# A change to a kernel

A Trainium2 kernel in Tile. Each change is traced through the code before it is run; then its result is given, and at the end why.

## The inputs

The reference program's inputs, by name, type and shape:

~~~text
x: float32 [4096, 64]
adj: float32 [4096, 4096]
L0_gnn_weight: float32 [64, 64]
L0_gnn_bias: float32 [64]
L1_gnn_W: float32 [64, 64]
L1_gnn_b: float32 [64]
L1_gnn_scale: float32 []
L1_gnn_Wq: float32 [64, 64]
L1_gnn_bq: float32 [64]
L1_gnn_scale_q: float32 []
L1_gnn_Wk: float32 [64, 64]
L1_gnn_bk: float32 [64]
L1_gnn_scale_k: float32 []
L1_gnn_att_bias: float32 []
L1_gnn_att_scale: float32 []
L2_gnn_W1: float32 [64, 64]
L2_gnn_wih1: float32 [192, 64]
L2_gnn_whh1: float32 [192, 64]
L2_gnn_bih1: float32 [192]
L2_gnn_bhh1: float32 [192]
L2_gnn_W2: float32 [64, 64]
L2_gnn_wih2: float32 [192, 64]
L2_gnn_whh2: float32 [192, 64]
L2_gnn_bih2: float32 [192]
L2_gnn_bhh2: float32 [192]
L3_gnn_W: float32 [64, 64]
~~~

## The kernel

This version passes the check below. Parts that the changes do not touch are left out, as marked.

~~~python
import math
from contextlib import ExitStack
import concourse.bass as bass
import concourse.tile as tile
from concourse import mybir
from concourse.masks import make_identity
from concourse._compat import with_exitstack
F32 = mybir.dt.float32
BF16 = mybir.dt.bfloat16
I32 = mybir.dt.int32
AF = mybir.ActivationFunctionType
ALU = mybir.AluOpType
AX = mybir.AxisListType
I16 = mybir.dt.int16
F8 = mybir.dt.float8e4
P = 128
D = 64
NH = 2
CW = 512
# ... lines 20 to 30 left out
def general_kernel(ctx: ExitStack, tc: tile.TileContext, t: dict, out: bass.AP):
    nc = tc.nc
    adjT = t["adjT"]
    N = adjT.shape[0]
    NB = N // P
# ... lines 36 to 38 left out
    const = ctx.enter_context(tc.tile_pool(name="const", bufs=1))
    keep = ctx.enter_context(tc.tile_pool(name="keep", bufs=1))
    adjp = ctx.enter_context(tc.tile_pool(name="adj", bufs=2))
# ... lines 42 to 45 left out
    accp = ctx.enter_context(tc.tile_pool(name="acc", bufs=1, space=bass.MemoryType.PSUM))
# ... lines 47 to 49 left out
    def load(name, shape, src):
        w = const.tile(shape, F32, name=name)
        nc.scalar.dma_start(w, src)
        return w
    def load_aug(name, w_src, b_src):
        w = const.tile([D + 1, w_src.shape[1]], F32, name=name)
        nc.scalar.dma_start(w[:D, :], w_src)
        nc.scalar.dma_start(w[D:D + 1, :], b_src)
        return w
    def load_scalar(name):
        s = t[name]
# ... lines 61 to 67 stand in the diff
        X.append(xh)
    ident = const.tile([P, P], F32, name="ident")
    make_identity(nc, ident)
    w0 = load("w0", [D, D], t["L0_w"])
    b0 = load("b0", [D, 1], t["L0_b"])
    w1 = load_aug("w1", t["L1_WT"], t["L1_b"])
# ... lines 74 to 80 left out
    w3 = load("w3", [D, D], t["L3_w"])
# ... lines 82 to 88 left out
    att_mul = const.tile([P, 1], F32, name="att_mul")
    nc.vector.reciprocal(att_mul, att_scale)
    nc.vector.tensor_scalar(att_mul, att_mul, 2.0, None, op0=ALU.mult)
    att_add = const.tile([P, 1], F32, name="att_add")
# ... lines 93 to 96 left out
    after = const.tile([P, P], F32, name="after")
    nc.vector.tensor_scalar(after, diff, 0.0, None, op0=ALU.is_gt)
# ... lines 99 to 106 left out
    def stat(name="st"):
        return small.tile([P, HB], F32, tag="st", name=name)
    def rows(s, w=D):
        return bcast(s[:, :, None], [P, HB, w])
    def sumsq(v, w=D):
        sq = nm_tile("sq")
# ... lines 113 to 124 left out
    def relu_ln(xh, dst):
        m = stat("mean")
        nc.vector.tensor_reduce(m, xh, AX.X, ALU.add)
        nc.vector.tensor_scalar(m, m, 1.0 / D, None, op0=ALU.mult)
        xc = nm_tile("xc")
        nc.vector.tensor_tensor(xc, xh, rows(m), ALU.subtract)
        v = sumsq(xc)
        nc.vector.tensor_scalar(v, v, 1.0 / D, LN_EPS, op0=ALU.mult, op1=ALU.add)
        nc.scalar.activation(v, v, AF.Sqrt)
        nc.vector.scalar_tensor_tensor(dst, xc, 0.0, rows(recip(v)), op0=ALU.max, op1=ALU.mult)
# ... lines 135 to 148 left out
    def fm_tile(name="fm", **kw):
        return feat.tile([D + 1, HN], F32, tag=kw.pop("tag", "fm"), name=name, **kw)
    def linear(fm, w, k):
        ps = wkp.tile([P, HB, D], F32, tag="wk", name="ps_l")
# ... lines 153 to 155 left out
    def to_nm(src, rows_in, slot, use):
        per = 1024 // slot
        for g in range(HB // per):
            ps = wkp.tile([P, per, slot], F32, tag="wk", name="ps_n")
            for j in range(per):
                b = g * per + j
                nc.tensor.transpose(ps[:, j, :rows_in], src[:rows_in, b * P:(b + 1) * P],
                                    ident[:rows_in, :rows_in])
            use(g * per, per, ps)
# ... lines 165 to 199 left out
    def evac_copy(m):
        def evac(h, accs):
            agg[h] = feat.tile([D + 2, HN], F32, tag="agg", name="agg", bufs=2)
            if m == D:
                nc.vector.memset(agg[h][D:D + 1, :], 1.0)
            for c in range(NCH):
                cols = slice(c * CW, (c + 1) * CW)
                if c % 2:
                    nc.vector.tensor_copy(agg[h][:m, cols], accs[c])
                else:
                    nc.scalar.activation(agg[h][:m, cols], accs[c], AF.Copy)
        return evac
    S = {}
    def s_tile(layer, h, w=D):
        s = keep.tile([P, HB, D + 2], F32, tag="S", name=f"S{layer}_{h}", bufs=4)
        S[layer, h] = s[:, :, :w]
# ... lines 216 to 218 left out
    def pre0(h):
        hn = nm_tile("h0")
        relu_ln(X[h], hn)
        fm = fm_tile("h0T")
        to_fm(hn, fm)
        nc.vector.tensor_copy(s_tile(0, h), linear(fm, w0, D))
    later = {}
    def weigh0(h, i, pair, s, a):
# ... lines 227 to 230 left out
        for j in (1, 0):
            first = i == 0 and j == 1
# ... lines 233 to 256 left out
        def add(g, n, ps):
            nc.vector.tensor_tensor(X[h][:, g:g + n, :], X[h][:, g:g + n, :], ps, ALU.add)
# ... lines 259 to 261 left out
    def lorentz(fm, w, es, dst, negate_time):
# ... lines 263 to 266 left out
        nc.vector.tensor_scalar(tm, tm, es, 1.1, op0=ALU.mult, op1=ALU.add)
        sq = sumsq(hs[:, :, 1:], D - 1)
# ... lines 269 to 276 left out
    def pre1(h):
        hn = nm_tile("h1")
        relu_ln(X[h], hn)
        fm = fm_tile("h1T")
# ... lines 281 to 314 left out
    def post1(h):
# ... lines 316 to 319 left out
        sq = nm_tile("sq1")
# ... lines 321 to 330 left out
    def source2(h, step, g, gT):
        G[step, h], GT[step, h] = g, gT
        to_fm(g, gT)
        nc.vector.tensor_copy(s_tile(2 + step, h), linear(gT, ggc_w[step][0], D))
# ... lines 335 to 338 left out
    def gates(h, step, dst):
        _, wih, whh = ggc_w[step]
# ... lines 341 to 362 left out
        g = nm_tile("g1", tag="g1", bufs=2)
# ... lines 364 to 375 left out
    def artanh(x):
        xc = stat("xc")
        nc.vector.tensor_scalar(xc, x, ARTANH_BOUND, None, op0=ALU.min)
# ... lines 379 to 381 left out
        nc.vector.scalar_tensor_tensor(q, xc, 1.0, q, op0=ALU.add, op1=ALU.mult)
# ... lines 383 to 390 left out
        nc.vector.scalar_tensor_tensor(p, p, 1.0, xc, op0=ALU.add, op1=ALU.mult)
        low = small.tile([P, HB], I32, tag="low", name="low", bufs=2)
        nc.vector.tensor_scalar(low, xc, 0.25, None, op0=ALU.is_lt)
# ... lines 394 to 402 left out
    def pre3(h):
        hn = nm_tile("h3")
        relu_ln(X[h], hn)
        fm = fm_tile("h3T")
# ... lines 407 to 419 left out
        nc.vector.tensor_scalar(g, g, 2.0, None, op0=ALU.mult)
        s = s_tile(4, h, D + 2)
# ... lines 422 to 428 stand in the diff
        def take(g, n, ps):
            nc.scalar.activation(v[:, g:g + n, :], ps[:, :, :D], AF.Copy)
            nc.vector.tensor_copy(den[:, g:g + n], ps[:, :, D])
            nc.vector.tensor_copy(alpha[:, g:g + n], ps[:, :, D + 1])
        to_nm(agg[h], D + 2, P, take)
        sgn = stat("sgn")
# ... lines 435 to 462 left out
NQ = 4
QB = 8
CB = 4
ST = 6 * CB
W0 = float(2.0 ** 27)
ARTANH_POLY = (0.12665942141368103, 0.14198115009486945, 0.20001985304354072, 0.3333331767428446, 1.0000000001971052)
class Layout:
# ... lines 470 to 478 stand in the diff
    def __init__(self, e, dur, ins, outs, run, kinds=()):
        self.e, self.dur, self.ins, self.outs, self.run, self.kinds = e, dur, ins, outs, run, kinds
def names(*aps):
    return [a.tensor.name for a in aps if isinstance(a, bass.AP)]
class Weave:
    LAG = dict(P=0.4, D=0.08, A=0.08, G=0.1, S=3.0)
    def __init__(self):
        self.t = dict.fromkeys("PDAGS", 0.0)
        self.at, self.used = {}, {}
        self.banks = {1: [0.0] * 4, 2: [0.0] * 2}
        self.kind = {}
        self.work, self.back, self.width = [], [], 2
        self.late = 0.0
        self.quiet = False
        self.dma = 0.0
# ... lines 494 to 496 left out
    def ready(self, e, ins, outs=(), kinds=()):
# ... lines 498 to 502 left out
        for k in set(kinds):
            free = sorted(self.banks[k])
# ... lines 505 to 513 left out
    def take(self, kind, make):
        free = self.banks[kind]
# ... lines 516 to 518 left out
        ps = make()
        self.kind[ps.tensor.name] = kind
        return ps
    def free(self, ps):
        k = ps.tensor.name
        self.banks[self.kind.pop(k)].append(self.used[k][0])
    def land(self, k, dur):
        self.dma = max(self.dma, self.t["P"]) + dur
        self.at[k] = self.dma + 2.4, "S"
    def add(self, gen, back=False):
        piece = [gen, None]
        (self.back if back else self.work).append(piece)
        self.step(piece, None)
    def step(self, piece, result):
# ... lines 533 to 556 left out
    def wait(self, ins, outs):
        until = self.ready("P", ins, outs)
# ... lines 559 to 578 left out
    def force(self, back=False):
# ... lines 580 to 582 left out
    def until(self, key, done):
        while key not in done:
            self.force()
    def finish(self):
        while self.work:
            self.force()
TABLES = {AF.Sigmoid: 0, AF.Tanh: 0, AF.Ln: 1, AF.Exp: 2}
class Engine:
    def __init__(self, weave, e, real, later):
        self.weave, self.e, self.real, self.later = weave, e, real, later
    def cost(self, name, n):
        if self.e == "D":
            return max(0.19, 0.13 + 1.09e-3 * n)
        if self.e == "A":
            return 0.2 + 0.9e-3 * n
        return 0.25 + 2.2e-3 * n
    def __getattr__(self, name):
        fn, w = getattr(self.real, name), self.weave
        def call(*args, **kw):
            outs = names(args[0], kw.get("accum_out"))
            ins = names(*args[1:], *(v for k, v in kw.items() if k != "accum_out"))
            n = max(math.prod(a.shape[1:]) for a in args if isinstance(a, bass.AP))
# ... lines 605 to 607 left out
            def run():
                more = 0.0
                if name == "activation" and args[2] in TABLES:
                    more = 1.3 if w.table != TABLES[args[2]] else 0.0
                    w.table = TABLES[args[2]]
                w.book(self.e, dur + more, ins, outs)
                if name == "dma_start":
                    for k in outs:
                        w.land(k, 1.4 if "whole" in k else 0.8)
                return fn(*args, **kw)
# ... lines 618 to 624 left out
def fast_kernel(ctx: ExitStack, tc: tile.TileContext, t: dict, out: bass.AP, flag: bass.AP):
    nc = tc.nc
    adjT = t["adjT"]
    N = adjT.shape[0]
    NB = N // P
    L = Layout()
    const = ctx.enter_context(tc.tile_pool(name="fconst", bufs=1))
    b1p = ctx.enter_context(tc.tile_pool(name="fb1", bufs=8))
    b2p = ctx.enter_context(tc.tile_pool(name="fb2", bufs=20))
    b4p = ctx.enter_context(tc.tile_pool(name="fb4", bufs=6))
# ... lines 635 to 637 left out
    weave = Weave()
    free = weave.free
    def one(name):
        return weave.take(1, lambda: psp.tile([P, CW], F32, tag="one", name=name, bufs=4))
    def two(name):
        return weave.take(2, lambda: psp.tile([P, 2 * CW], F32, tag="two", name=name, bufs=2))
    def bank(kind, name):
        return one(name) if kind == 1 else two(name)[:, :CW]
    def b2(name, shape=(P, QB, D), dtype=F32):
        return b2p.tile(list(shape), dtype, tag="b2", name=name)
    def stat(name, n):
        return small.tile([P, ST], F32, tag="st", name=name)[:, :n]
    V, S_, G_, Y_ = (Engine(weave, e, real, False) for e, real in
# ... lines 651 to 666 stand in the diff
    ident = const.tile([P, P], F32, name="fident")
    make_identity(nc, ident)
    diff = b2("diff", (P, P))
    nc.gpsimd.iota(diff, pattern=[[-1, P]], base=0, channel_multiplier=1, allow_small_or_imprecise_dtypes=True)
    after = b2("after", (P, P))
    V.tensor_scalar(after, diff, 0.0, None, op0=ALU.is_gt)
    tri = const.tile([P, P], BF16, name="ftri")
    V.scalar_tensor_tensor(tri, ident, -MAX_NEIGH, after, op0=ALU.mult, op1=ALU.add)
# ... lines 675 to 696 stand in the diff
        r = stat("rc", v.shape[1])
        yield DV.reciprocal(r, v)
        return r
    def rsqrt(v):
        n = v.shape[1]
# ... lines 702 to 704 left out
        a, u, z = stat("nt", n), stat("nu", n), stat("ny", n)
# ... lines 706 to 708 left out
        yield DV.scalar_tensor_tensor(y, a, 5.0, y, op0=ALU.add, op1=ALU.mult)
        yield DV.tensor_tensor(a, y, y, ALU.mult)
# ... lines 711 to 722 stand in the diff
    def book_pe(o, lhsT, rhs, passes):
        k, m, n = lhsT.shape[0], math.prod(lhsT.shape[1:]), math.prod(rhs.shape[1:])
# ... lines 725 to 728 left out
        weave.book("P", dur + ((0.18 if passes == 4 else 0.115) if tiled != weave.tiled else 0.0), names(lhsT, rhs), names(o))
        weave.tiled = tiled
    def mm(o, lhsT, rhs, start=True, stop=True):
        weave.wait(names(lhsT, rhs), names(o))
        book_pe(o, lhsT, rhs, 4 if lhsT.dtype == F32 else 1)
        nc.tensor.matmul(o, lhsT, rhs, start=start, stop=stop, skip_group_check=True)
# ... lines 735 to 737 left out
    def PE(ins, run, dur, kinds=()):
        return Op("P", dur, names(*ins), (), run, kinds)
    def like(o, rhs):
        return o if len(rhs.shape) == 2 else o.rearrange("p (j n) -> p j n", n=rhs.shape[2])
    def transpose4(src, kind, dst):
        def run():
            ps = bank(kind, "ps_t")
            for j in range(4):
                turn4(ps[:, j * P:(j + 1) * P], src[:, 2 * j:2 * j + 2, :].rearrange("p t d -> p (t d)"))
            return ps
        ps = yield PE([src], run, 0.6, [kind])
        yield AC.activation(dst, ps, AF.Copy)
        free(ps)
    def linear4(fm, weights, kind):
        def run():
            ps = bank(kind, "ps_l")
            for j in range(4):
                mm(ps[:, j * P:(j + 1) * P], fm[:, j * P:(j + 1) * P], weights)
            return ps
# ... lines 757 to 795 stand in the diff
        def run():
            ps = bank(kind, "ps_n")
            for j in range(4):
                turn4(ps[:, j * P:(j + 1) * P], a[:, j * P:(j + 1) * P])
            return ps
        ps = yield PE([a], run, 0.7, [kind])
        return blocks(ps)
# ... lines 803 to 833 stand in the diff
            if j == 15:
                r = stat("odd", 1)
                yield DV.tensor_reduce(r, odd, AX.X, ALU.add)
                yield DV.tensor_tensor(odds, odds, r, ALU.add)
        def run():
            ps = two("flag_ps")
            mm(ps[:1, :1], odds, ones)
            return ps
# ... lines 842 to 870 stand in the diff
                return
            q, b, w0, w1 = waiting[0]
            if b == NB - 1:
                acc[q] = [one(f"acc{c}") for c in (0, 1)]
            for c in (0, 1):
                add_hm(acc[q], 0, b, c, w0[c], b == NB - 1)
            add_hm(acc[q], 0, b - 1, 0, w1[0], False)
            yield
            add_hm(acc[q], 0, b - 1, 1, w1[1], False)
            for i, wt in enumerate((w0, w1)):
                for c in (0, 1):
                    add_lo(acc[q], 0, b - i, c, wt[c], b - i == 0)
            waiting.pop(0)
# ... lines 884 to 896 stand in the diff
                w0 = turn(q, b)
                weave.draw()
                next(first, None)
                weave.draw()
                w1 = turn(q, b - 1)
                weave.draw()
# ... lines 903 to 916 stand in the diff
            for x in cnt:
                free(x)
        begin1()
        while waiting:
            for _ in sums():
                weave.draw()
    x_spill = {}
# ... lines 924 to 931 stand in the diff
    S1, kT = {}, {}
    def lorentz(hs, e):
        n = len(hs) * QB
        tm, ss = stat("tm", n), stat("ss", n)
        for i, h in enumerate(hs):
            part = slice(i * QB, (i + 1) * QB)
            sq = b2("sq")[:, :, :D - 1]
            yield AC.activation(sq, h[:, :, 1:], AF.Square)
            yield AC.activation(tm[:, part], h[:, :, 0], AF.Sigmoid)
            yield DV.tensor_reduce(ss[:, part], sq, AX.X, ALU.add)
            yield DV.tensor_scalar(tm[:, part], tm[:, part], e[i], 0.1, op0=ALU.mult, op1=ALU.add)
        t2, f = stat("t2", n), stat("f", n)
        yield DV.scalar_tensor_tensor(t2, tm, 2.0, tm, op0=ALU.add, op1=ALU.mult)
# ... lines 945 to 951 left out
    def pre1(q, X):
# ... lines 953 to 956 left out
        fm = b2("h1T", (P, CW))
        yield from transpose4(h, 1, fm)
        hs = b2("hs")
        ps = yield from linear4(fm, w("w1"), 1)
        yield DV.tensor_tensor(hs, blocks(ps), w("b1")[:, None, :].to_broadcast([P, QB, D]), ALU.add)
# ... lines 962 to 965 left out
        fm = b2("hlT", (P, CW))
        yield from transpose4(S1[q], 1, fm)
        hk, hq = b2("hk"), b2("hq")
        for g in range(2):
            def run():
                ps = one("ps_kq")
                for j in range(2):
                    mm(ps[:, j * 2 * P:(j + 1) * 2 * P], fm[:, (2 * g + j) * P:(2 * g + j + 1) * P], w("wkq"))
                return ps
# ... lines 975 to 999 left out
    def weigh(q, i, c):
        kb = kT[i // 4][:, (i % 4) * P:(i % 4 + 1) * P]
        ps = two("score").rearrange("p (j n) -> p j n", j=2)
        for j in range(2):
            half = slice(j * D, (j + 1) * D)
            mm(ps[:, j, :], kb[half, :], qd[q][c][half, :])
        g = b4p.tile([P, 2, CW], F32, tag="b4", name="sig")
        S_.activation(g, ps, AF.Sigmoid, bias=att_add, scale=att_mul)
# ... lines 1008 to 1017 left out
    def stream1():
        acc, behind = [], []
        def add(c, q, i, gs):
            if i == 0:
                acc.append(one(f"acc{c}"))
            for j in range(2):
                b = 2 * i + j
                mm(acc[c][j * D:(j + 1) * D, :], S1[b // QB][:, b % QB, :], gs[c][:, j, :],
                   start=i == 0, stop=i == NB // 2 - 1)
# ... lines 1027 to 1051 left out
    X = {}
    def post1(q, acc, kind):
        a = yield from evac(acc)
        X[q] = b2(f"X{q}")
        yield SY.dma_start(flat(X[q]), x_spill[q])
        sup = b2("sup")
        ps = yield from to_nm(a, kind)
        sq = b2("sq")
        yield AC.activation(sq, ps, AF.Square)
        yield AC.activation(sup, ps, AF.Copy)
        free(ps)
        s = stat("space", QB)
        yield DV.tensor_reduce(s, sq[:, :, 1:], AX.X, ALU.add)
        yield DV.tensor_tensor(s, s, sq[:, :, 0], ALU.subtract)
        a = stat("abs", QB)
        yield DV.tensor_scalar(a, s, -1.0, 1e-8, op0=ALU.mult, op1=ALU.max)
        yield DV.tensor_tensor(s, s, a, ALU.max)
        r = yield from rsqrt(s)
        yield DV.tensor_tensor(sup, sup, rows(r), ALU.mult)
# ... lines 1071 to 1086 stand in the diff
        mx = [b2(f"mx{c}", (P, CW)) for c in (0, 1)]
        xT = b2("xT", (P, CW))
        g = g_spill[step, q]
        Y_.dma_start(mx[0][lo, :], g[lo, :])
        Y_.dma_start(mx[1][hi, :], g[hi, :])
        Y_.dma_start(xT, g)
        state[step, q] = mx, xT
    def sum2(acc, layer, q, bs):
# ... lines 1095 to 1111 left out
    def layer2(step, post):
        layer = 2 + step
        pieces = [range(k * QB, (k + 1) * QB) for k in range(NQ)]
        accs = {}
        for k, bs in enumerate(pieces[:-1]):
            weave.until((layer, k), DONE)
            for q in (0, 1):
                if k == 0:
                    accs[q] = [one(f"acc{c}") for c in (0, 1)]
# ... lines 1121 to 1126 stand in the diff
            for bs in pieces[-1:] if q < 2 else pieces:
                sum2(accs[q], layer, q, bs)
            if step and q == NQ - 1:
                weave.quiet = True
            take2(q, step, accs.pop(q))
            weave.add(post(q))
    def take2(q, step, acc):
        lo, hi = slice(0, D), slice(D, P)
        mx = state[step, q][0]
        mt = b2("mt", (P, CW))
        for c, (own, other) in enumerate(((lo, hi), (hi, lo))):
            S_.activation(mt[other, :], acc[c][own, :], AF.Copy)
# ... lines 1139 to 1149 stand in the diff
            o = ps[0][:, half * CW:(half + 1) * CW]
            for c in (0, 1):
                k = (4 * c + i) * D
                mm(o[lo if c == 0 else hi, :], gw[:, k:k + D], mx[c])
        yield PE(mx, lambda: gate(rz, 0, 0), 0.9, [2, 2])
        yield PE(mx, lambda: gate(ih, 1, 2), 0.9, [2])
        r = b2("r", (P, CW))
        yield AC.activation(r, rz[0][:, :CW], AF.Sigmoid, bias=gate_b[:, 2 * step:2 * step + 1])
        yield PE(mx, lambda: gate(ih, 0, 3), 0.9)
# ... lines 1159 to 1161 left out
        free(ih[0])
        z = b2("z", (P, CW))
        yield AC.activation(z, rz[0][:, CW:], AF.Sigmoid, bias=gate_b[:, 2 * step + 1:2 * step + 2])
        free(rz[0])
        yield AC.activation(r, r, AF.Tanh, bias=gb[:, 2:3])
        yield DV.tensor_tensor(xT, xT, r, ALU.subtract)
        yield DV.tensor_tensor(xT, xT, z, ALU.mult)
        yield DV.tensor_tensor(xT, xT, r, ALU.add)
        return xT
# ... lines 1171 to 1177 stand in the diff
        kind = 1 if q < NQ - 1 else 2
        def run():
            ps = bank(kind, "ps_o")
            for j in range(4):
                turn4(ps[:, j * P:(j + 1) * P], o[:, j * P:(j + 1) * P])
            return ps
        ps = yield PE([o], run, 0.6, [kind])
        yield DV.scalar_tensor_tensor(X[q], blocks(ps), 0.0, X[q], op0=ALU.max, op1=ALU.add)
        free(ps)
        yield from pre3(q, kind)
    def lengths(s):
        yield DV.tensor_scalar(s, s, NORM_EPS2, None, op0=ALU.max)
# ... lines 1190 to 1198 left out
    def artanh2(x, between=()):
        nb = x.shape[1]
        xc = stat("axc", nb)
        yield DV.tensor_scalar(xc, x, ARTANH_BOUND, None, op0=ALU.min)
# ... lines 1203 to 1205 left out
        yield DV.scalar_tensor_tensor(q, xc, 1.0, q, op0=ALU.add, op1=ALU.mult)
# ... lines 1207 to 1209 left out
        yield DV.tensor_scalar(low, xc, 0.25, None, op0=ALU.is_lt)
# ... lines 1211 to 1221 left out
    def pre3(q, kind):
        hn = b2("h3")
        yield from relu_ln(X[q], hn)
        fm = b2("h3T", (P, CW))
        yield from transpose4(hn, kind, fm)
        ps = yield from linear4(fm, w("w3"), kind)
# ... lines 1228 to 1230 left out
        ss = stat("ss", 2 * QB)
        for i, v in enumerate((hn, mx)):
            sq = b2("sq")
# ... lines 1234 to 1240 left out
        yield DV.scalar_tensor_tensor(a, a, 0.5, c, op0=ALU.mult, op1=ALU.mult)
        yield DV.tensor_scalar(a, a, TANH_CLAMP, None, op0=ALU.min)
# ... lines 1243 to 1248 left out
        yield DV.scalar_tensor_tensor(a, a, 2.0, mr, op0=ALU.mult, op1=ALU.mult)
# ... lines 1250 to 1252 left out
        for c in range(2):
            half = slice(c * CB, (c + 1) * CB)
# ... lines 1255 to 1257 left out
            S3[q, c] = b2(f"S3_{q}_{c}", (P, CB, W3), BF16)
            vs.append((v, S3[q, c]))
            nc.gpsimd.memset(S3[q, c][:, :, 3 * e:], 1.0)
        for v, s in vs:
            yield AC.activation(s[:, :, :e], v, AF.Copy)
        for v, s in vs:
            yield DV.tensor_tensor(v, v, s[:, :, :e], ALU.subtract)
        for v, s in vs:
            yield AC.activation(s[:, :, e:2 * e], v, AF.Copy)
# ... lines 1267 to 1273 stand in the diff
            v = [two("acc3")] if place > 1 else [one("acc3") for _ in range(2)]
            dst[u] = lo, [x.rearrange("p (k n) -> p k n", n=256) for x in v]
        start, v = dst[u]
        for d in range(CB):
            o = v[0][:, d, :W3] if len(v) == 1 else v[d // 2][:, d % 2, :W3]
            cols = slice((u % 2) * CW + d * P, (u % 2) * CW + (d + 1) * P)
            for b in range(lo, hi):
                mm(o, A8[u // 2][b // 2][:, b % 2, cols], S3[b // QB, b % QB // CB][:, b % CB, :],
# ... lines 1282 to 1284 left out
    def layer3():
        half = NB // 2
# ... lines 1287 to 1294 left out
        for lo, hi in ((0, 1), (1, 2), (2, 3), (3, 4)):
# ... lines 1296 to 1300 left out
        weave.quiet = False
# ... lines 1302 to 1309 left out
        while weave.back:
# ... lines 1311 to 1314 left out
    group = []
    def summed(u, parts3, alone=False):
        group.append((u, parts3))
# ... lines 1318 to 1324 stand in the diff
        alpha = stat("alpha", CB)
        at = 0
        for ps in dst.pop(u)[1]:
            k = ps.shape[1]
            o = n65[:, at:at + k, :]
            S_.activation(o, ps[:, :, :e], AF.Copy)
            S_.activation(alpha[:, at:at + k], ps[:, :, 3 * e], AF.Copy)
            V.tensor_tensor(o, o, ps[:, :, e:2 * e], ALU.add)
            V.tensor_tensor(o, o, ps[:, :, 2 * e:3 * e], ALU.add)
# ... lines 1334 to 1339 left out
    def post3(parts3):
        nb = CB * len(parts3)
        sgn, den, ss = stat("sgn", nb), stat("den", nb), stat("ss", 2 * nb)
        part = [slice(i * CB, (i + 1) * CB) for i in range(len(parts3))]
        vs = [n65[:, :, :D] for u, (n65, al) in parts3]
        for h, v, (u, (n65, al)) in zip(part, vs, parts3):
# ... lines 1346 to 1348 left out
            sq = b2("sq")
# ... lines 1350 to 1361 left out
        def between():
            yield DV.tensor_tensor(ratio, n[:, nb:], r[:, :nb], ALU.mult)
            for h, v in zip(part, vs):
                yield DV.scalar_tensor_tensor(v, v, 0.0, rows(r[:, nb:][:, h]), op0=ALU.max, op1=ALU.mult)
        a = yield from artanh2(t, between())
        for h, (u, (n65, al)) in zip(part, parts3):
            yield DV.scalar_tensor_tensor(a[:, h], a[:, h], 0.25, al, op0=ALU.mult, op1=ALU.mult)
        yield DV.scalar_tensor_tensor(a, a, ARTANH_MAX, ratio, op0=ALU.min, op1=ALU.mult)
        yield AC.activation(a, a, AF.Tanh)
        for h, v, (u, (n65, al)) in zip(part, vs, parts3):
            yield DV.tensor_tensor(v, v, rows(a[:, h]), ALU.mult)
# ... lines 1373 to 1391 stand in the diff
def pack_consts(given):
    import numpy as np
    L = Layout()
    c = np.zeros((P, L.n), np.float32)
    def put(name, a, r=0, col=0):
        a = np.asarray(a, np.float32)
        s = L.at[name].start + col
        c[r:r + a.shape[0], s:s + a.shape[1]] = a
    def diag(name, a):
        put(name, a)
        put(name, a, D, a.shape[1])
    diag("w0", given("L0_gnn_weight"))
    diag("w1", given("L1_gnn_W").T)
    diag("wkq", np.concatenate([given("L1_gnn_Wk").T, given("L1_gnn_Wq").T], 1))
# ... lines 1406 to 1426 stand in the diff
                put(f"gb{i}", np.concatenate([b, b]).reshape(P, 1), 0, 3 * j + g)
    return c
def kernel(**inputs):
    import numpy as np
    import concourse.bacc as bacc
    from concourse.bass_utils import run_bass_kernel_spmd
    def given(name):
        return np.asarray(inputs[name])
    def row(name):
        return given(name).reshape(1, -1)
# ... lines 1437 to 1443 stand in the diff
        "L1_WkT": transposed("L1_gnn_Wk"), "L1_bk": row("L1_gnn_bk"), "L1_scale_k": row("L1_gnn_scale_k"),
        "L1_att_bias": row("L1_gnn_att_bias"), "L1_att_scale": row("L1_gnn_att_scale"),
        "L3_w": given("L3_gnn_W"),
    }
    for i in (1, 2):
        host[f"L2_W{i}"] = given(f"L2_gnn_W{i}")
        for g in ("ih", "hh"):
            host[f"L2_w{g}{i}T"] = transposed(f"L2_gnn_w{g}{i}")
# ... lines 1452 to 1455 left out
    for name, a in host.items():
        arrays[f"in_{name}"] = np.ascontiguousarray(a)
        aps[name] = nc.dram_tensor(f"in_{name}", a.shape, mybir.dt.from_np(a.dtype), kind="ExternalInput").ap()
    out = nc.dram_tensor("out_x", host["x"].shape, F32, kind="ExternalOutput").ap()
    with tile.TileContext(nc) as tc:
        with tc.tile_pool(name="flag", bufs=1) as flagp:
            flag = flagp.tile([1, 1], I32, name="flag")
            others = fast_kernel(tc, aps, out, flag)
# ... lines 1464 to 1467 stand in the diff
~~~

## The check

Each version is built for the chip and then run in the instruction-level simulator with its race detector on. The run must end, and the outputs must be finite and agree with the reference within bounds. A version can fail by a data race, a semaphore race, a deadlock, NaN or inf, wrong values, a read of memory that it has not written, or a refusal by the build. The simulator fills memory that was never written with NaN and refuses most reads of bytes that still belong to an earlier tile. Tile gives a tile its slot at its first write; tiles of one tag take their slots in the order in which the code first writes them, while other ready work may be reordered; a deadlock over slots is found when the kernel is built. The race detector takes semaphore waits and drains, with what follows from them, as order. Queue order serves between TensorE's matmuls and transposes, except in the row-tile case below; on another engine it does not order a compute instruction's write after an earlier compute instruction's read, whatever the distance. It also counts as data races, when nothing orders them, two engines on one PSUM bank and 32-partition quadrant, reads included; two matmuls from different row tiles of one tiling mode into one bank and quadrant; and two Pool instructions in which different Q7 cores both read or both write the same 16 partitions, the cores being counted from each operand's start partition. A wait on an engine's compute instruction covers its earlier compute instructions. Most reads of SBUF or PSUM bytes last written under another tensor's name are refused, padding included.

## Change 1, to the kernel above

~~~diff
--- before.py
+++ after.py
@@ -61,7 +61,7 @@
         return load(name + "_c", [P, 1],
                     bass.AP(tensor=s.tensor, offset=s.offset, ap=[[0, P], [1, 1]]))
     X = []
-    x_nm = t["x"].rearrange("(b p) d -> p b d", p=P)
+    x_nm = t["x"]
     for h in range(NH):
         xh = keep.tile([P, HB, D], F32, name=f"X{h}")
         nc.sync.dma_start(xh, x_nm[:, h * HB:(h + 1) * HB, :])
@@ -422,7 +422,7 @@
         nc.vector.tensor_tensor(s[:, :, :D], mx, rows(g), ALU.mult)
         nc.vector.tensor_scalar(s[:, :, D], g, -1.0, None, op0=ALU.add)
         nc.vector.memset(s[:, :, D + 1], 1.0)
-    out_nm = out.rearrange("(b p) d -> p b d", p=P)
+    out_nm = out
     def post3(h):
         v = nm_tile("num")
         den, alpha = stat("den"), stat("alpha")
@@ -470,9 +470,9 @@
     def __init__(self):
         self.n = 0
         self.at = {}
-        for name, width in (("w0", 2 * D), ("w1", 2 * D), ("wkq", 4 * D), ("gw1", 2 * D), ("gw2", 2 * D),
-                            ("w3", 2 * D), ("b1", D), ("bkq", 2 * D), ("b0", 1), ("gb1", 6), ("gb2", 6),
-                            ("scales", 5), ("g1", 8 * D), ("g2", 8 * D)):
+        for name, width in (("w0", 2 * D), ("w1", 2 * D), ("wkq", 4 * D), ("w3", 2 * D), ("b0", D), ("b1", D),
+                            ("bkq", 2 * D), ("gb1", 6), ("gb2", 6), ("scales", 5),
+                            ("g1", 8 * D), ("g2", 8 * D), ("m1", 5 * D), ("m2", 5 * D)):
             self.at[name] = slice(self.n, self.n + width)
             self.n += width
 class Op:
@@ -651,16 +651,44 @@
                      (("D", nc.vector), ("A", nc.scalar), ("G", nc.gpsimd), ("S", nc.sync)))
     DV, AC, GP, SY = (Engine(weave, x.e, x.real, True) for x in (V, S_, G_, Y_))
     ctx.enter_context(tc.manual_schedule())
+    A8 = [[const.tile([P, 2, 2 * CW], F8, name=f"A{q}_{i}") for i in range(NB // 2)] for q in range(NQ)]
+    tiles = [(q, b) for q in range(NQ) for b in range(NB)[::-1]]
+    def direct(n):
+        return n < 2 or n % 4 == 3
+    whole, casts, fresh = {}, [], []
+    def load0(n):
+        q, b = tiles[n]
+        a = adjT[b * P:(b + 1) * P, q * 2 * CW:(q + 1) * 2 * CW]
+        if direct(n):
+            whole[n] = b4p.tile([P, 2 * CW], F32, tag="b4", name="whole")
+            Y_.dma_start(whole[n], a)
+        else:
+            weave.land(A8[q][b // 2].tensor.name + "odd" * (b % 2), 1.45)
+            nc.gpsimd.dma_start(A8[q][b // 2][:, b % 2, :], a)
+    def cast0(n):
+        q, b = tiles[n]
+        a, o = whole.pop(n), A8[q][b // 2][:, b % 2, :]
+        if n < 2:
+            S_.activation(o[:, :CW], a[:, :CW], AF.Copy, saturate=False)
+            V.tensor_copy(o[:, CW:], a[:, CW:], saturate=False)
+        else:
+            S_.activation(o[:, :CW], a[:, :CW], AF.Copy, saturate=False)
+            yield
+            S_.activation(o[:, CW:], a[:, CW:], AF.Copy, saturate=False)
+        fresh.append(a)
+        weave.at[o.tensor.name + "odd" * (b % 2)] = weave.at[o.tensor.name]
     W = const.tile([P, L.at["scales"].stop], F32, name="W")
-    x_nm = t["x"].rearrange("(b p) d -> p b d", p=P)
+    x_nm = t["x"]
     xq = {}
-    def load_x(q):
+    def load_x(q, eng):
         xq[q] = b2(f"x{q}")
-        Y_.dma_start(xq[q], x_nm[:, q * QB:(q + 1) * QB, :])
-        weave.at[xq[q].tensor.name] = 6.0 + 1.0 * (NQ - 1 - q), "S"
-    for q in range(NQ)[::-1]:
-        load_x(q)
-    S_.dma_start(W, t["consts"][:, :L.at["scales"].stop])
+        eng.dma_start(xq[q], x_nm[:, q * QB:(q + 1) * QB, :])
+    weave.dma = 0.5
+    load0(0)
+    load_x(3, Y_)
+    load0(1)
+    load_x(2, Y_)
+    load0(2)
     def w(name, a=0, b=None):
         s = L.at[name]
         return W[:, s.start + a:s.stop if b is None else s.start + b]
@@ -675,22 +703,25 @@
     upd = const.tile([P, P], BF16, name="fupd")
     V.tensor_scalar(upd, tri, -1.0, 1.0, op0=ALU.mult, op1=ALU.add)
     es = const.tile([P, 3], F32, name="es")
-    S_.activation(es, w("scales", 0, 3), AF.Exp)
     att_mul = const.tile([P, 1], F32, name="fatt_mul")
-    V.reciprocal(att_mul, w("scales", 4, 5))
-    V.tensor_scalar(att_mul, att_mul, 2.0, None, op0=ALU.mult)
     att_add = const.tile([P, 1], F32, name="fatt_add")
-    V.tensor_tensor(att_add, att_mul, w("scales", 3, 4), ALU.add)
     gate_b = const.tile([P, 4], F32, name="gate_b")
-    for i in (1, 2):
-        V.tensor_tensor(gate_b[:, 2 * i - 2:2 * i], w(f"gb{i}", 0, 2), w(f"gb{i}", 3, 5), ALU.add)
-    A8 = [[const.tile([P, 2, 2 * CW], F8, name=f"A{q}_{i}") for i in range(NB // 2)] for q in range(NQ)]
+    def constants():
+        yield AC.activation(es, w("scales", 0, 3), AF.Exp)
+        yield DV.reciprocal(att_mul, w("scales", 4, 5))
+        yield DV.tensor_scalar(att_mul, att_mul, 2.0, None, op0=ALU.mult)
+        yield DV.tensor_tensor(att_add, att_mul, w("scales", 3, 4), ALU.add)
+        for i in (1, 2):
+            yield DV.tensor_tensor(gate_b[:, 2 * i - 2:2 * i], w(f"gb{i}", 0, 2), w(f"gb{i}", 3, 5), ALU.add)
     def rows(s, width=D):
         return s[:, :, None].to_broadcast([P, s.shape[1], width])
-    def squares(v, nb=QB):
-        sq = b2("sq")[:, :nb, :v.shape[2]]
-        yield AC.activation(sq, v, AF.Square)
-        s = stat("ss", nb)
+    def squares(v, dve=False):
+        sq = b2("sq")[:, :v.shape[1], :v.shape[2]]
+        if dve:
+            yield DV.tensor_tensor(sq, v, v, ALU.mult)
+        else:
+            yield AC.activation(sq, v, AF.Square)
+        s = stat("ss", v.shape[1])
         yield DV.tensor_reduce(s, sq, AX.X, ALU.add)
         return s
     def recip(v):
@@ -711,12 +742,12 @@
         yield DV.scalar_tensor_tensor(a, a, -0.5 * (3.0 / 8.0) ** 3, v, op0=ALU.mult, op1=ALU.mult)
         yield DV.scalar_tensor_tensor(z, a, 1.5 * 3.0 / 8.0, y, op0=ALU.add, op1=ALU.mult)
         return z
-    def relu_ln(x, dst):
-        m = stat("mean", QB)
+    def relu_ln(x, dst, dve=False):
+        m = stat("mean", x.shape[1])
         yield DV.tensor_reduce(m, x, AX.X, ALU.add)
-        xc = b2("xc")
+        xc = b2("xc")[:, :x.shape[1]]
         yield DV.scalar_tensor_tensor(xc, rows(m), -1.0 / D, x, op0=ALU.mult, op1=ALU.add)
-        v = yield from squares(xc)
+        v = yield from squares(xc, dve)
         yield DV.tensor_scalar(v, v, 1.0 / D, LN_EPS, op0=ALU.mult, op1=ALU.add)
         r = yield from rsqrt(v)
         yield DV.scalar_tensor_tensor(dst, xc, 0.0, rows(r), op0=ALU.max, op1=ALU.mult)
@@ -757,39 +788,46 @@
         return (yield PE([fm], run, 0.9, [kind]))
     def flat(v):
         return v.rearrange("p b d -> p (b d)")
-    def split3(ps, scale, hm, lo):
-        yield AC.activation(hm[:, :, :D], ps, AF.Copy, scale=scale)
-        r = b2("rest")
+    def split3(ps, scale, hm, lo, psum=True, dve=False):
+        r = b2("rest")[:, :ps.shape[1]]
+        if dve:
+            yield DV.tensor_scalar(hm[:, :, :D], ps, scale, None, op0=ALU.mult)
+        else:
+            yield AC.activation(hm[:, :, :D], ps, AF.Copy, scale=scale)
         yield DV.scalar_tensor_tensor(r, ps, scale, hm[:, :, :D], op0=ALU.mult, op1=ALU.subtract)
-        free(ps)
-        yield AC.activation(hm[:, :, D:], r, AF.Copy)
+        if psum:
+            free(ps)
+        if dve:
+            yield DV.tensor_copy(hm[:, :, D:], r)
+        else:
+            yield AC.activation(hm[:, :, D:], r, AF.Copy)
         yield DV.tensor_tensor(lo, r, hm[:, :, D:], ALU.subtract)
     HM, LO = {}, {}
     DONE = set()
-    def parts(layer, q):
-        HM[layer, q] = b2(f"hm{layer}_{q}", (P, QB, 2 * D), BF16)
-        LO[layer, q] = b1p.tile([P, QB, D], BF16, tag="b1", name=f"lo{layer}_{q}")
-        return HM[layer, q], LO[layer, q]
+    def parts(layer, q, c=None):
+        key, n = ((layer, q), QB) if c is None else ((layer, q, c), CB)
+        HM[key] = b2(f"hm{layer}_{q}", (P, n, 2 * D), BF16)
+        LO[key] = b1p.tile([P, n, D], BF16, tag="b1", name=f"lo{layer}_{q}")
+        return HM[key], LO[key]
+    def source(layer, b):
+        key = layer, b // QB, b % QB // CB
+        return (key, b % CB) if key in HM else (key[:2], b % QB)
     def blocks(v):
         return v.rearrange("p (b d) -> p b d", d=D)
     def add_hm(acc, layer, b, c, rhs, first, last=False):
-        o = like(acc[c], rhs)
-        mm(o, HM[layer, b // QB][:, b % QB, :], rhs, start=first, stop=last)
+        key, i = source(layer, b)
+        mm(like(acc[c], rhs), HM[key][:, i, :], rhs, start=first, stop=last)
     def add_lo(acc, layer, b, c, rhs, last):
-        o = like(acc[c], rhs)[c * D:(c + 1) * D]
-        mm(o, LO[layer, b // QB][:, b % QB, :], rhs, start=False, stop=last)
-    def evac(acc, bias=None):
+        key, i = source(layer, b)
+        mm(like(acc[c], rhs)[c * D:(c + 1) * D], LO[key][:, i, :], rhs, start=False, stop=last)
+    def evac(acc):
         lo, hi = slice(0, D), slice(D, P)
         a, mt = b2("agg", (P, CW)), b2("mt", (P, CW))
         sides = ((lo, hi), (hi, lo))
         for ps, (own, other) in zip(acc, sides):
             yield AC.activation(mt[own, :], ps[other, :], AF.Copy)
         for ps, (own, other) in zip(acc, sides):
-            if bias is None:
-                yield DV.tensor_tensor(a[own, :], ps[own, :], mt[own, :], ALU.add)
-            else:
-                yield DV.scalar_tensor_tensor(a[own, :], ps[own, :], bias[own, :], mt[own, :],
-                                              op0=ALU.add, op1=ALU.add)
+            yield DV.tensor_tensor(a[own, :], ps[own, :], mt[own, :], ALU.add)
             free(ps)
         return a
     def to_nm(a, kind):
@@ -803,31 +841,31 @@
     def a8(q, b):
         v = A8[q][b // 2][:, b % 2, :].rearrange("p (j c n) -> p c j n", c=2, n=P)
         return lambda c: v[:, c]
-    def pre0(q):
-        h = b2("h0")
-        yield from relu_ln(xq[q], h)
-        fm = b2("h0T", (P, CW))
-        yield from transpose4(h, 1, fm)
-        yield from split3(blocks((yield from linear4(fm, w("w0"), 1))), W0, *parts(0, q))
-        DONE.add((0, q))
+    def pre0(q, c=None):
+        x = xq[q] if c is None else xq[q][:, c * CB:(c + 1) * CB]
+        h = b2("h0")[:, :x.shape[1]]
+        dve = q > 1
+        yield from relu_ln(x, h, dve)
+        yield from split3(h, W0, *parts(0, q, c), psum=False, dve=dve)
+        DONE.add((0, q) if c is None else (0, q, c))
     ones = const.tile([P, 1], F32, name="fones")
     V.memset(ones, 1.0)
     odd = const.tile([P, 16], F32, name="odd")
     odds = const.tile([P, 1], F32, name="odds")
     V.memset(odds, 0.0)
     V.memset(odd, 0.0)
-    lead = [13]
-    depth = [5]
+    lead = [13.0]
+    depth = [1]
     def checks():
-        todo = [(b, c) for c in range(NQ) for b in range(NB)]
+        todo = [(b, q) for n, (q, b) in enumerate(tiles) if not direct(n)]
         loaded, n = [], 0
-        while todo or loaded:
-            while todo and len(loaded) < depth[0] and not (loaded and weave.dma > weave.t["P"] + lead[0]):
+        while todo or loaded or fresh:
+            while (todo and len(loaded) < depth[0]
+                   and not (weave.dma > weave.t["P"] + lead[0] and (loaded or fresh))):
                 b, c = todo.pop(0)
-                a = b4p.tile([P, 2 * CW], F32, tag="b4", name="whole")
-                Y_.dma_start(a, adjT[b * P:(b + 1) * P, c * 2 * CW:(c + 1) * 2 * CW])
-                loaded.append(a)
-            a, j = loaded.pop(0), n % 16
+                loaded.append(b4p.tile([P, 2 * CW], F32, tag="b4", name="whole"))
+                Y_.dma_start(loaded[-1], adjT[b * P:(b + 1) * P, c * 2 * CW:(c + 1) * 2 * CW])
+            a, j = (fresh or loaded).pop(0), n % 16
             n += 1
             yield DV.scalar_tensor_tensor(a, a, 0.0, a, op0=ALU.not_equal, op1=ALU.not_equal,
                                           accum_out=odd[:, j:j + 1])
@@ -842,29 +880,31 @@
         ps = yield PE([odds], run, 0.3, [2])
         yield DV.tensor_copy(flag, ps[:1, :1])
         free(ps)
-    tiles = [(q, b) for q in range(NQ) for b in range(NB)[::-1]]
-    def load0(n):
-        if n < len(tiles):
-            q, b = tiles[n]
-            weave.land(A8[q][b // 2].tensor.name, 1.45)
-            nc.gpsimd.dma_start(A8[q][b // 2][:, b % 2, :], adjT[b * P:(b + 1) * P, q * 2 * CW:(q + 1) * 2 * CW])
     def stream0():
         cols = [slice(c * CW, (c + 1) * CW) for c in (0, 1)]
         cnt, acc, waiting = [], {}, []
         def turn(q, b):
             n = q * NB + NB - 1 - b
             a = a8(q, b)
+            weave.at[A8[q][b // 2].tensor.name] = weave.at[A8[q][b // 2].tensor.name + "odd" * (b % 2)]
             wt = b2("w", (P, 2 * CW), I16)
             for c in (0, 1):
                 if b < NB - 1:
                     before = a8(q, b + 1)(c)
                     mm(like(cnt[c], before), upd, before, start=False, stop=False)
                 mm(like(cnt[c], a(c)), tri, a(c), start=b == NB - 1, stop=b == 0)
-                if c == 0 or b % 2 == 0:
+                if c == 0 or b % 2 == 0 or n < 12:
                     S_.activation(wt[:, cols[c]], cnt[c], AF.Relu, scale=-128.0)
                 else:
                     V.tensor_scalar(wt[:, cols[c]], cnt[c], -128.0, 0.0, op0=ALU.mult, op1=ALU.max)
-            load0(n + 12)
+            if n + 12 < len(tiles) and not direct(n + 12):
+                load0(n + 12)
+            if n + 8 < len(tiles) and direct(n + 8):
+                load0(n + 8)
+            if n + 4 in whole:
+                casts.append(cast0(n + 4))
+            if n % 2 and casts and next(casts[0], 0) == 0:
+                casts.pop(0)
             return [wt[:, x].bitcast(BF16) for x in cols]
         def sums():
             if not waiting:
@@ -884,13 +924,13 @@
             if b == 1:
                 weave.add(post0(q, acc.pop(q)))
         def here(item):
-            part = 0, item[1] // QB
+            part = source(0, item[1])[0]
             return part in DONE and weave.ready("P", names(LO[part])) <= weave.t["P"]
         for q in range(NQ):
             cnt[:] = [two(f"cnt{c}")[:, :CW] for c in (0, 1)]
             for b in range(1, NB, 2)[::-1]:
                 if len(waiting) > 3:
-                    weave.until((0, waiting[0][1] // QB), DONE)
+                    weave.until(source(0, waiting[0][1])[0], DONE)
                 first = second = iter(())
                 if waiting and (len(waiting) > 3 or here(waiting[0])):
                     first = second = sums()
@@ -903,14 +943,21 @@
                 next(second, None)
                 weave.draw()
                 waiting.append((q, b, w0, w1))
+                if q == 0 and b in (NB - 1, NB - 3):
+                    load_x((b - NB + 3) // 2, S_)
+                    weave.add(pre0((b - NB + 3) // 2))
+                if q == 0 and b == NB - 3:
+                    weave.add(checks(), back=True)
+                if q == 0 and b == NB - 9:
+                    S_.dma_start(W, t["consts"][:, :L.at["scales"].stop])
+                    weave.add(constants())
                 if len(waiting) > 2 and here(waiting[0]):
                     for _ in sums():
                         weave.draw()
                 if b == NB // 2 + 1:
-                    xq[q] = b2(f"x{q}")
-                    Y_.dma_start(xq[q], x_nm[:, q * QB:(q + 1) * QB, :])
+                    load_x(q, Y_)
                     if q == 0:
-                        weave.add(checks(), back=True)
+                        depth[0] = 2
                     if q == NQ - 1:
                         load1(0)
                         depth[0] = 2
@@ -924,8 +971,9 @@
     q_spill = {}
     def post0(q, acc):
         X = xq.pop(q)
-        a = yield from evac(acc, w("b0"))
-        ps = yield from to_nm(a, 1)
+        yield DV.tensor_tensor(X, X, w("b0")[:, None, :].to_broadcast([P, QB, D]), ALU.add)
+        a = yield from evac(acc)
+        ps = blocks((yield from linear4(a, w("w0"), 1)))
         yield DV.tensor_tensor(X, X, ps, ALU.add)
         free(ps)
         yield from pre1(q, X)
@@ -1071,16 +1119,16 @@
         yield DV.tensor_tensor(X[q], X[q], sup, ALU.add)
         g = b2("g0")
         yield from relu_ln(X[q], g)
+        yield from split3(g, 1.0, *parts(2, q), psum=False)
+        DONE.add((2, q))
         gT = b2("gT", (P, CW))
         yield from transpose4(g, kind, gT)
-        yield from source2(q, 0, gT, kind)
+        yield from spill2(q, 0, gT)
     g_spill = {}
-    def source2(q, step, gT, kind):
+    def spill2(q, step, gT):
         g_spill[step, q] = dram.tile([P, CW], F32, name=f"gs{step}_{q}")
         yield AC.dma_start(g_spill[step, q], gT)
-        ps = yield from linear4(gT, w(f"gw{step + 1}"), kind)
-        yield from split3(blocks(ps), 1.0, *parts(2 + step, q))
-        DONE.add((2 + step, q))
+        DONE.add(("spill", step, q))
     state = {}
     def load2(step, q):
         lo, hi = slice(0, D), slice(D, P)
@@ -1121,6 +1169,7 @@
                 sum2(accs[q], layer, q, bs)
         weave.until((layer, NQ - 1), DONE)
         for q in range(NQ):
+            weave.until(("spill", step, q), DONE)
             load2(step, q)
             if q > 1:
                 accs[q] = [one(f"acc{c}") for c in (0, 1)]
@@ -1139,11 +1188,29 @@
         for c, (own, other) in enumerate(((lo, hi), (hi, lo))):
             V.tensor_tensor(mx[c][other, :], acc[c][other, :], mt[other, :], ALU.add)
             free(acc[c])
+    gate_w = []
+    def load_gates(step):
+        g, m = b2(f"g{step}", (P, 8 * D)), b2(f"m{step}", (P, 5 * D))
+        gate_w.append(g)
+        Y_.dma_start(g, t["consts"][:, L.at[f"g{step + 1}"]])
+        Y_.dma_start(m, t["consts"][:, L.at[f"m{step + 1}"]])
+        def run():
+            ps = two("ps_g")
+            mm(ps[:, :3 * D], m[:, :2 * D], m[:, 2 * D:])
+            return ps
+        ps = yield PE([m], run, 0.4, [2])
+        for c, half in enumerate((slice(D, P), slice(0, D))):
+            o = g[half, 4 * c * D:(4 * c + 4) * D]
+            yield AC.activation(o[:, :2 * D], ps[half, :2 * D], AF.Copy)
+            yield AC.activation(o[:, 3 * D:], ps[half, 2 * D:3 * D], AF.Copy)
+        free(ps)
+        DONE.add(("gates", step))
     def gates(q, step):
         lo, hi = slice(0, D), slice(D, P)
         mx, xT = state.pop((step, q))
         gw, gb = gate_w[step], w(f"gb{step + 1}")
         rz, ih = [None], [None]
+        assert ("gates", step) in DONE
         def gate(ps, half, i):
             if ps[0] is None:
                 ps[0] = two("rz" if ps is rz else "ih")
@@ -1171,7 +1238,10 @@
     def post2a(q):
         x = yield from gates(q, 0)
         yield AC.activation(x, x, AF.Relu)
-        yield from source2(q, 1, x, 1 if q < NQ - 1 else 2)
+        ps = yield from to_nm(x, 1 if q < NQ - 1 else 2)
+        yield from split3(ps, 1.0, *parts(3, q))
+        DONE.add((3, q))
+        yield from spill2(q, 1, x)
     def post2b(q):
         o = yield from gates(q, 1)
         DONE.add(("gates", q))
@@ -1267,7 +1337,7 @@
         for v, s in vs:
             yield DV.tensor_tensor(s[:, :, 2 * e:3 * e], v, s[:, :, e:2 * e], ALU.subtract)
         DONE.add((4, q))
-    out_nm = out.rearrange("(b p) d -> p b d", p=P)
+    out_nm = out
     dst = {}
     def sum3(u, place, lo, hi):
         if u not in dst:
@@ -1318,7 +1388,7 @@
         if alone or len(group) == 3:
             weave.add(post3(group[:]))
             group.clear()
-    out_nm = out.rearrange("(b p) d -> p b d", p=P)
+    out_nm = out
     def take3(u, more=None):
         e = D + 1
         n65 = b2("n65", (P, CB, e))
@@ -1373,19 +1443,21 @@
             x = X[u // 2][:, (u % 2) * CB:(u % 2 + 1) * CB, :]
             yield DV.tensor_tensor(x, x, v, ALU.add)
             yield SY.dma_start(out_nm[:, u * CB:(u + 1) * CB, :], x)
-    weave.dma = 5.2
-    for n in range(12):
-        load0(n)
-    for q in range(NQ)[::-1]:
-        weave.add(pre0(q))
+    for n in range(3, 12):
+        if n < 8 or not direct(n):
+            load0(n)
+    for n in range(2):
+        for _ in cast0(n):
+            pass
+    for c in (1, 0):
+        weave.add(pre0(NQ - 1, c))
+    weave.add(pre0(NQ - 2))
     stream0()
     lead[0] = math.inf
     stream1()
     depth[0] = 4
-    gate_w = []
     for step in range(2):
-        gate_w.append(b2(f"g{step}", (P, 8 * D)))
-        Y_.dma_start(gate_w[step], t["consts"][:, L.at[f"g{step + 1}"]])
+        weave.add(load_gates(step))
         layer2(step, post2b if step else post2a)
     others = layer3()
     return others
@@ -1406,21 +1478,16 @@
     diag("w3", given("L3_gnn_W"))
     put("b1", np.broadcast_to(given("L1_gnn_b"), (P, D)))
     put("bkq", np.broadcast_to(np.concatenate([given("L1_gnn_bk"), given("L1_gnn_bq")]), (P, 2 * D)))
-    for r in (0, D):
-        put("b0", given("L0_gnn_bias").reshape(D, 1), r)
+    put("b0", np.broadcast_to(given("L0_gnn_bias"), (P, D)))
     for i, name in enumerate(("scale", "scale_q", "scale_k", "att_bias", "att_scale")):
         put("scales", np.broadcast_to(given("L1_gnn_" + name).reshape(1, 1), (P, 1)), 0, i)
     for i in (1, 2):
-        diag(f"gw{i}", given(f"L2_gnn_W{i}"))
+        wt = given(f"L2_gnn_W{i}").T
         ih, hh = given(f"L2_gnn_wih{i}").T, given(f"L2_gnn_whh{i}").T
+        put(f"m{i}", np.concatenate([wt, wt, ih], 1))
         for par in range(2):
-            x, m = (0, D) if par == 0 else (D, 0)
-            for g, (wm, wx) in enumerate(((0, 0), (1, 1), (None, 2), (2, None))):
-                col = (4 * par + g) * D
-                if wm is not None:
-                    put(f"g{i}", ih[:, wm * D:(wm + 1) * D], m, col)
-                if wx is not None:
-                    put(f"g{i}", hh[:, wx * D:(wx + 1) * D], x, col)
+            for g in range(3):
+                put(f"g{i}", hh[:, g * D:(g + 1) * D], par * D, (4 * par + g) * D)
         for j, name in enumerate(("bih", "bhh")):
             for g in range(3):
                 b = given(f"L2_gnn_{name}{i}")[g * D:(g + 1) * D]
@@ -1437,7 +1504,7 @@
     def transposed(name):
         return np.ascontiguousarray(given(name).T)
     host = {
-        "x": given("x"), "adjT": transposed("adj"),
+        "x": np.ascontiguousarray(given("x").reshape(-1, P, D).transpose(1, 0, 2)), "adjT": transposed("adj"),
         "L0_w": given("L0_gnn_weight"), "L0_b": given("L0_gnn_bias").reshape(-1, 1),
         "L1_WT": transposed("L1_gnn_W"), "L1_b": row("L1_gnn_b"), "L1_scale": row("L1_gnn_scale"),
         "L1_WqT": transposed("L1_gnn_Wq"), "L1_bq": row("L1_gnn_bq"), "L1_scale_q": row("L1_gnn_scale_q"),
@@ -1464,4 +1531,4 @@
             with tc.If(others > 0):
                 general_kernel(tc, aps, out)
     r = run_bass_kernel_spmd(nc, [arrays], core_ids=[0])
-    return r.results[0]["out_x"]
+    return r.results[0]["out_x"].transpose(1, 0, 2).reshape(-1, D)
~~~

### Trace

1. The diff, hunk by hunk.
- `x_nm`, `out_nm`: DRAM views become `t["x"]` and `out`; the host reshapes `x` to [P, blocks, D].
- `Layout`: drops `gw1`, `gw2`; `b0` becomes D wide; adds `m1`, `m2`.
- Preamble: `A8` moves up; `direct`, `whole`, `casts`, `fresh`, a two-way `load0`, `cast0`; `load_x` takes an engine.
- `constants()`: the small setup becomes a generator; `W` loads later.
- `squares`, `relu_ln`, `split3`: variable block counts, a `dve` switch, optional PSUM.
- `parts`, `source`, `add_hm`, `add_lo`: keys may have a half-block index.
- `evac` loses its bias; `pre0` loses `w0` and feeds `split3` from SBUF.
- `checks`: takes `fresh` tiles as well as its own loads.
- `turn`: changed prefetch, cast dispatch and an Act/Vector choice.
- `stream0`, `post0`: x loads, constants, checks; `w0` and `b0` applied after the sum.
- Layer 2: `spill2`, `load_gates`, a PE product of `wt` and `ih`; `pack_consts` follows.
- Start-up: loads 3 to 11, two casts, three `pre0` pieces.
- Host output transpose.

2. x layout. Host `x` is `reshape(-1, P, D).transpose(1, 0, 2)`, so element [p, b, d] is row b*128+p, the same as the old rearrange. The output has that shape, and `transpose(1, 0, 2).reshape(-1, D)` undoes it. Closed by that return line.

3. Constants. `W` spans 128+128+256+128+64+64+128+6+6+5 = 913 columns, against 1106 before, so it shrinks. `b0` is broadcast over 128 rows and added with `w("b0")[:, None, :]`, which matches [P, QB, D]. Does anything read `W` before its DMA? `pre0` no longer uses `w("w0")`, and `constants()` is added directly after `S_.dma_start(W, ...)`. `post0` starts at b == 1, later. Closed.

4. Layer 0 algebra. Old: A(hW)+b. New: (Ah) in `evac`, then `linear4(a, w("w0"), 1)`, with `b0` added to X. These are equal. The keys of `source` are (0, 3, 0) and (0, 3, 1) for q = 3 and (0, q) otherwise. `DONE` gets the same forms, and `HM` holds the split keys from the first step of each `pre0(3, c)`, before `stream0`. Closed.

5. Gate weights. `m` is [wt | wt | ih] in rows 0 to 63 and zero below, from `np.zeros`. `mm(ps[:, :3 * D], m[:, :2 * D], m[:, 2 * D:])` gives W·ih in both halves, 192 fp32 columns, inside the 512-column bank limit of the Trainium skill's PSUM page. For c = 0, hh sits in rows 0 to 63 and the product goes to rows 64 to 127, columns 0-1 and 3; column 2 stays zero. For c = 1 the halves swap. `take2` puts the sum in `mx[0][hi]`, `mx[1][lo]`, so the halves agree. Closed.

6. A side question: `DONE.add(("gates", step))` shares its form with `DONE.add(("gates", q))` in `post2b`, so keys 0 and 1 exist early. Whether anything waits on the latter is not settled by the lines printed; this stays undecided.

7. Now `A8`. Which tiles are cast? `direct(n)` is `n < 2 or n % 4 == 3`, so it holds for n = 0, 1, 3, 7, 11, 15 and so on. For such n `load0` fills only an F32 `whole[n]`; the fp8 bytes `A8[q][b // 2][:, b % 2, :]` are written by `cast0(n)` alone. For the other n the gpsimd DMA writes them with a cast, and the Trainium skill's DMA page gives casting DMAs to GpSimd. Those are legal.

8. Start-up loads by hand. `load0(0)`, `load0(1)`, `load0(2)` run first. The loop `for n in range(3, 12)` with `n < 8 or not direct(n)` then runs n = 3 (direct), 4, 5, 6, 7 (direct), 8, 9, 10, and skips 11. So `whole` holds 0, 1, 3, 7. The loop `for n in range(2)` exhausts `cast0(0)` and `cast0(1)`. `whole` now holds 3 and 7.

9. Dispatch in `turn`, where n = q*NB + NB-1-b.
- n = 0: `if n + 4 in whole` asks for 4, absent.
- n = 1: asks for 5; n = 2: asks for 6; both absent.
- n = 3: asks for 7, present, so `cast0(7)` is queued and, n being odd, its first half is issued; `load0(11)` follows from n + 8.
- n = 5: the second half of 7 is issued, the generator ends, and it is popped.
- n = 7: reads tile 7, written by now, and queues 11.
- A middle trip, n = 11: reads 11, cast at n = 7 and 9; queues 15.
- The last trip: n = 4*NB-5 queues 4*NB-1, finished two turns later. Steady state is sound.

10. Does any call reach `cast0(3)`? The dispatch index is n + 4 with n ≥ 0, so its least value is 4. The start-up loop covers 0 and 1. No other line calls `cast0`. Tile 3 is loaded to `whole[3]` and never popped, cast, or put on `fresh`. The suspicion that the start-up covers it fails at `for n in range(2)`.

11. Is tile 3 read? n = 3 is q = 0, b = NB-4. `turn(0, NB - 4)` issues `mm(like(cnt[c], a(c)), tri, a(c), ...)` with `a = a8(0, NB - 4)`, which is `A8[0][(NB-4)//2][:, 0, :]` since NB is even. Could another write reach those bytes? The neighbour, n = 2, b = NB-3, writes `[:, 1, :]` of the same tile through `load0(2)`. Only that half is written. The tile therefore has a slot, and Tile has a write to order against, but the half at index 0 has none. The scheduling table gives no exception at build either: the lookup `weave.at[name]` for even b finds the entry that the turn of b = NB-3 stored under the bare name.

12. What do those bytes hold? `A8` is in a bufs=1 pool with its own slot, so nothing legitimate was put there before. The simulator fills unwritten memory with NaN. The matmul into `cnt` reads those bytes, and the one with `upd` at n = 4 reads them once more. This does not depend on the schedule.

13. Remaining places. `checks` also never sees tile 3, which weakens the flag but comes after the read. `b4` has 6 slots: `whole` 0, 1, 3, 7 are four, and tile 3's has no reader after its DMA, so it can be released. `spill2` precedes `load2` by `weave.until(("spill", step, q), DONE)`. `split3` with `psum=False` skips `free`, and `post2a` leaves it True with a `to_nm` bank. These close. Support for `saturate=False` is not shown and is left open.

14. Weighing. The missing cast of tile 3 is certain on every schedule and is met in the fourth `turn` of the first quarter, before layer 0 has a result. The shared `("gates", ...)` keys are only possible trouble and much later. Forecast: the version fails when the matmul reads the half of `A8[0][(NB-4)//2]` that no instruction wrote. Forecast: the version fails when the matmul reads the half of `A8[0][(NB-4)//2]` that no instruction wrote; NaN spreading from it is the consequence.

Verdict before the run: it reads memory that it has not written, or goes out of bounds (chance of passing: 5 in 100).

### Result

The version read memory that it had not written, or went out of bounds.

~~~text
RuntimeError: Attempt to read data for sbuf tensor A0_14_95 (id: 21) accessed memory that's uninitialized
~~~

## Trying a fix

Step 10 found it: tile 3 is never cast. `A0_14` is `A8[0][14]`, blocks 28 and 29, so `NB` is 32; step 11's `turn(0, 28)` reads its unwritten half. Classing tile 3 as not direct sends it through the casting load and into the todo list of `checks`, without another `b4` tile.

~~~diff
--- before.py
+++ after.py
@@ -655,5 +655,5 @@
     tiles = [(q, b) for q in range(NQ) for b in range(NB)[::-1]]
     def direct(n):
-        return n < 2 or n % 4 == 3
+        return n < 2 or n > 3 and n % 4 == 3
     whole, casts, fresh = {}, [], []
     def load0(n):
~~~

The start-up loop still calls `load0(3)`, which now writes the fp8 half before the fourth turn reads it. Tiles 0 and 1 keep their start-up casts, and 7, 11 and later ones are queued by `turn`. No extra `b4` slot is held before `checks` runs. The Pool queue has one more load, and the modelled schedule shifts slightly. The chief risk is a later fault that this one hid, such as the shared `("gates", ...)` keys. Chance of passing: 77 in 100.

The patched version passed the check.

The run confirms that block 28 of the first quarter is now written before it is read; the patched version was not run on a chip. The patch cures the fault. It gives up the direct route for tile 3, whose fp32 values `checks` now fetches in a load of its own. The start-up loop `for n in range(2)` was another place to mend, with `cast0(3)` added; that was not run. The run does not test the gate keys or the other hunks alone.

## Why change 1 failed

Bytes must be written before they are read: the check and the message give this rule, and a tile whose other half is written does not satisfy it.

Before the change one route protected these lines. `for n in range(12)` and then `load0(n + 12)` sent every tile through the casting DMA, so no second step could be missed.

A chip would be harmed (not run): the matmul would take leftover SBUF bytes as adjacency, and that block of `adjT` would never enter the sums.

The trace in hindsight. The forecast was right. Steps 8 to 11 decided it.

Step 4 is false in "`HM` holds the split keys from the first step": `parts(0, q, c)` is evaluated only after `yield from relu_ln(x, h, dve)` has run through its operations. The body of `step` is left out. Step 1's "loads 3 to 11" is loose: as step 8 says, the start-up skips 11.

Two doubts, the shared `("gates", ...)` keys of step 6 and `saturate=False` of step 13, stand unchanged in the patched version and did not fail there in the simulator.

To carry over. When a change splits a set of tiles between two loading routes and a look-ahead dispatches the second step of one route, list the first members of that route and check that start-up or the smallest look-ahead index reaches each.
